# A change to a kernel

A Trainium2 kernel in raw Bass. Each change is traced through the code before it is run; then its result is given, and at the end why.

## The inputs

The reference program's inputs, by name, type and shape:

~~~text
L0_attn_x: float32 [4, 1024, 256]
L0_attn_norm_scale: float32 [256]
L0_attn_w_in: float32 [256, 1024]
L0_attn_conv_w: float32 [4, 1, 512]
L0_attn_conv_b: float32 [512]
L0_attn_A_log: float32 [512, 16]
L0_attn_D: float32 [512]
L0_attn_w_xproj: float32 [512, 48]
L0_attn_w_dt: float32 [16, 512]
L0_attn_b_dt: float32 [512]
L0_attn_w_out: float32 [512, 256]
L0_ffn_norm_weight: float32 [256]
L0_ffn_router_w: float32 [8, 256]
L0_ffn_sw1: float32 [256, 1024]
L0_ffn_sb1: float32 [1024]
L0_ffn_sw2: float32 [1024, 256]
L0_ffn_sb2: float32 [256]
L0_ffn_ew1: float32 [8, 256, 1024]
L0_ffn_eb1: float32 [8, 1024]
L0_ffn_ew2: float32 [8, 1024, 256]
L0_ffn_eb2: float32 [8, 256]
~~~

## The kernel

This version passes the check below. Parts that the changes do not touch are left out, as marked.

~~~python
from contextlib import ExitStack
import concourse.bass as bass
from concourse import mybir
ALU = mybir.AluOpType
ACT = mybir.ActivationFunctionType
F32 = mybir.dt.float32
I32 = mybir.dt.int32
U32 = mybir.dt.uint32
AX_X = mybir.AxisListType.X
ds = bass.ds
P = 128
TC = 512
NSUB = TC // P
class Chain:
    def __init__(self, eng, sem):
        self.eng, self.sem, self.before, self.n = eng, sem, 0, 0
    def start(self, before):
        self.before, self.n = before, 0
# ... lines 19 to 24 left out
def build(nc, x, norm_scale, w_in, conv_w, conv_b, A_log, D_skip, w_xproj, w_dt, b_dt, w_out,
          norm_weight, router_w, sw1, sb1, sw2, sb2, ew1, eb1, ew2, eb2, out):
    NB, L, D = x.shape
    T = NB * L
    NT = T // TC
    HALVES = L // TC
    NSUBS = T // P
    DI = w_in.shape[1] // 2
    CH = DI // P
    N = A_log.shape[1]
    R = w_dt.shape[0]
    K = conv_w.shape[0]
    DC = D // P
    E, H = eb1.shape
    HC = H // P
    O = ew2.shape[2]
    TOPK = 2
    MC = 2 * CH
# ... lines 43 to 66 left out
    with ExitStack() as whole:
        def sem(name):
            return whole.enter_context(nc.semaphore(name))
        def alloc(ctx):
            return lambda name, shape, dt=F32: ctx.enter_context(nc.sbuf_tensor(name, shape, dt))
        sb = alloc(whole)
        xall = sb("xall", [P, NSUBS, D])
        ident = sb("ident", [P, P])
# ... lines 75 to 85 left out
        psP = whole.enter_context(nc.psum_tensor("psP", [P, 2, TC], F32))
        def vec(name, i=0):
            a = vec_at[name] + i
            return vecs[:, a:a + 1]
# ... lines 90 to 100 left out
        xr = sb("xr", [P, NSUB, D])
        xnT = sb("xnT", [P, DC, TC])
        xraw = sb("xraw", [P, 2, CH, TC + K - 1])
        xs = sb("xs", [P, CH, TC])
        res = sb("res", [P, 2, CH, TC])
        delta = sb("delta", [P, 2, CH, TC])
        u = sb("u", [P, 2, CH, TC])
        spe = sb("spe", [P, CH, TC])
        spr = sb("spr", [P, CH, TC])
        proj = sb("proj", [R + 2 * N, TC])
        NX = 3
        X = sb("X", [P, NX, CH, TC])
# ... lines 113 to 171 left out
        gat = sb("gat", [P, 2, NSUB, TOPK, D])
# ... lines 173 to 175 left out
        fin = sb("fin", [P, 2, NSUB, D])
# ... lines 177 to 182 left out
        s_setup = sem("s_setup")
        s_ssq = sem("s_ssq")
        xr_ready = sem("xr_ready")
        p_full = sem("p_full")
        p_free = [sem(f"p_free{i}") for i in range(2)]
# ... lines 188 to 193 stand in the diff
        sp_link = sem("sp_link")
        delta_ready = sem("delta_ready")
        u_ready = sem("u_ready")
        bx_ready = sem("bx_ready")
        dA_ready = sem("dA_ready")
# ... lines 199 to 241 left out
        slots4_ready = sem("slots4_ready")
        gathered = [sem(f"gathered{i}") for i in range(2)]
        v4_ready = sem("v4_ready")
        sq4_ready = sem("sq4_ready")
        f_link = sem("f_link")
# ... lines 247 to 267 stand in the diff
            if not isinstance(count, int) or count > 0:
                eng.wait_ge(sem, count)
        def stage1_over(eng):
            for i in range(2):
                eng.wait_ge(p_free[i], NT * USES // 2)
        def stage3_over(eng):
            for i in range(2):
                eng.wait_ge(eo_out[i], 16 * (NBLK // 2))
# ... lines 276 to 278 left out
        SETUP = 3 + K * CH + CH + 1
        UBC = [len(range(i, N, NBC)) for i in range(NBC)]
        @block.gpsimd
        def _(pool):
            nc.gpsimd.memset(ident[:], 0.0).then_inc(s_const, 1)
            nc.gpsimd.memset(tri[:], 1.0).then_inc(s_const, 1)
            nc.gpsimd.memset(ones[:], 1.0).then_inc(s_const, 1)
            pool.wait_ge(s_const, 3)
            nc.gpsimd.affine_select(out=ident[:], in_=ident[:], compare_op=ALU.not_equal, fill=1.0, base=0,
# ... lines 288 to 304 stand in the diff
                pool.wait_ge(bc_here[n % NBC], tile_count(b, half, 16 * UBC[n % NBC], 16 * (n // NBC + 1)))
                after(pool, y_acc, tile_count(b, half, N, n - NX + 1 if n >= NX else 0))
# ... lines 307 to 320 stand in the diff
            nc.gpsimd.memset(base[:, 0, :], 0.0).then_inc(s_c2, 1)
            nc.gpsimd.iota(region[:], pattern=[[REGION, E]], base=0, channel_multiplier=0,
                           allow_small_or_imprecise_dtypes=True).then_inc(s_c2, 1)
            nc.gpsimd.iota(blk_no[:], pattern=[[1, NBLK]], base=0, channel_multiplier=0,
                           allow_small_or_imprecise_dtypes=True).then_inc(s_c2, 1)
            pool.wait_ge(s_c2, 5)
            nc.gpsimd.affine_select(out=lower[:], in_=lower[:], compare_op=ALU.is_gt, fill=0.0, base=0,
                                    pattern=[[1, E], [-1, E]], channel_multiplier=0).then_inc(s_c2, 1)
            def one_pass(k):
                pool.wait_ge(nrm_ready, k + 1)
                pool.wait_ge(slots_ready, k + 1)
                settled(pool)
                for j in range(TOPK):
                    for s in range(NSUB):
                        nc.gpsimd.indirect_dma_start(
                            out=rows_dram, out_offset=bass.IndirectOffsetOnAxis(ap=slots_now[:, j, s:s + 1], axis=0),
                            in_=nrm[:, s, :], in_offset=None).then_inc(scattered, 16)
            one_pass(0)
            with pool.Fori(1, NT) as k:
                one_pass(k)
            def gather(b, half):
                pool.wait_ge(slots4_ready, b * HALVES + (half + 1))
# ... lines 343 to 350 left out
            def one_pass(b):
                for half in range(HALVES):
                    gather(b, half)
            one_pass(0)
            with pool.Fori(1, NB) as b:
                one_pass(b)
        @block.sync
        def _(sp):
            sp.dma_start(xall[:], xt.rearrange("(t p) d -> p t d", p=P)).then_inc(s_x, 16)
            for name, src, n in vec_parts:
                sp.dma_start(vrows[vec_at[name]:vec_at[name] + n, :], src).then_inc(s_w1, 16)
            sp.dma_start(A_s[:], A_log.rearrange("(c p) n -> p c n", p=P)).then_inc(s_w1, 16)
            sp.dma_start(w_in_s[:], w_in.rearrange("(c p) n -> p c n", p=P)).then_inc(s_w1, 16)
            sp.dma_start(w_xp_s[:], w_xproj.rearrange("(c p) n -> p c n", p=P)).then_inc(s_w1, 16)
# ... lines 365 to 385 stand in the diff
            sp.dma_start(sw2_s[:], sw2.rearrange("(c p) n -> p c n", p=P)).then_inc(s_w2, 16)
            sp.dma_start(sb2_s[:], sb2.rearrange("(a n) -> a n", a=1).broadcast_to([P, O])).then_inc(s_w2, 16)
            for e in range(E):
                sp.dma_start(ew1_s[:, e], ew1[e].rearrange("(c p) n -> p c n", p=P)).then_inc(s_w3, 16)
                sp.dma_start(ew2_s[:, e], ew2[e].rearrange("(c p) n -> p c n", p=P)).then_inc(s_w3, 16)
            sp.wait_ge(s_c2, 6)
            for i in range(SPARE):
                sp.dma_start(rows_dram[E * REGION + i * P:E * REGION + (i + 1) * P, :], zero[:]).then_inc(zeroed, 16)
            sp.wait_ge(table_ready, 1)
            with sp.Fori(0, E) as e:
                row = sp.value_load(tail_row[0:1, ds(e, 1)], min_val=0, max_val=(E - 1) * REGION + T)
                sp.dma_start(rows_dram[ds(row, P), :], zero[:]).then_inc(zeroed, 16)
            sp.wait_ge(zeroed, 16 * (SPARE + E))
            sp.wait_ge(scattered, 16 * TOPK * NSUBS)
            sp.dma_start(eb2_s[:], eb2.rearrange("(a e) n -> a e n", a=1).broadcast_to([P, E, O])).then_inc(s_eb2, 16)
            def load_block(i, par):
                row = sp.value_load(block_row[0:1, ds(i, 1)], min_val=0, max_val=ROWS - P)
                sp.dma_start(xb[:, par, :], rows_dram[ds(row, P), :]).then_inc(xb_here[par], 16)
            def store_block(i, par):
                sp.wait_ge(eo_ready, i + 1)
                sp.dma_start(eo_dram[ds(i * P, P), :], eo[:, par, :]).then_inc(eo_out[par], 16)
            for i in range(2):
                load_block(i, i)
            def one_pass(t):
                for par in range(2):
                    sp.wait_ge(T_done, t * 2 + (par + 1))
                    load_block(t * 2 + (par + 2), par)
                    store_block(t * 2 + par, par)
# ... lines 414 to 418 left out
            def one_pass(b):
                for half in range(HALVES):
                    sp.wait_ge(fin_ready, b * HALVES + (half + 1))
                    sp.dma_start(ot.rearrange("(t p) d -> p t d", p=P)[:, ds(b * (HALVES * NSUB) + half * NSUB, NSUB), :],
                                 fin[:, half]).then_inc(out_done[half], 16)
            one_pass(0)
            with sp.Fori(1, NB) as b:
                one_pass(b)
            for half in range(HALVES):
                sp.wait_ge(out_done[half], 16 * NB)
        @block.scalar
        def _(act):
            act.wait_ge(s_x, 16)
            for t in range(NSUBS):
                ins = nc.scalar.activation(spe[:, 0, 0:D], xall[:, t, :], ACT.Square,
                                           accum_out=rstd1[:, t:t + 1]).then_inc(s_ssq, 1)
                act.wait_ge(s_ssq, t + 1)
            act.wait_ge(s_setup, 1)
            nc.scalar.activation(rstd1[:], rstd1[:], ACT.Sqrt).then_inc(s_ssq, 1)
            act.wait_ge(s_w1, W1_DMAS * 16)
            nc.scalar.activation(A_s[:], A_s[:], ACT.Exp).then_inc(s_ssq, 1)
# ... lines 440 to 479 stand in the diff
                v = n * CH + c
# ... lines 481 to 495 stand in the diff
                                 ACT.Copy).then_inc(rwT_ready, 1)
            def one_pass(k):
                act.wait_ge(v_ready, k * 2 + 1)
                nc.scalar.activation(sc[:, 1, :], sc[:, 0, :], ACT.Sqrt).then_inc(sq_ready, 1)
                act.wait_ge(x2_ready, k + 1)
                for s in range(NSUB):
                    nc.scalar.activation(junk[:], xall[:, k * NSUB + s, :], ACT.Square,
                                         accum_out=sc[:, 3, s:s + 1]).then_inc(ss_ready, 1)
                    act.wait_ge(ss_ready, k * NSUB + (s + 1))
                act.wait_ge(v_ready, k * 2 + 2)
                nc.scalar.activation(sc[:, 5, :], sc[:, 4, :], ACT.Sqrt).then_inc(sq_ready, 1)
                for d in range(DC):
                    act.wait_ge(tr_full, k * DC + (d + 1))
                    nc.scalar.activation(nT[:, d, :], psA[:, d, :], ACT.Copy,
                                         scale=vec("norm_weight", d)).then_inc(nT_ready, 1)
                act.wait_ge(logit_full, k + 1)
                nc.scalar.activation(prob[:], psA[:, 0, 0:NSUB * E].rearrange("p (s e) -> p s e", s=NSUB),
                                     ACT.Exp, scale=-1.0).then_inc(prob_ready, 1)
                for m in range(HC):
                    act.wait_ge(h_full, k * HC + (m + 1))
                    after(act, o_done, k * HC + max(m - 1, 0))
                    nc.scalar.activation(hT2[:, m % NH, :], psP[:, m % 2, :], ACT.Relu,
                                         bias=vec("sb1", m)).then_inc(relu_done, 1)
# ... lines 519 to 521 left out
            def scale_rows(i, par):
                act.wait_ge(T_done, i + 1)
                for d in range(DC):
                    ins = nc.scalar.activation(nTb[:, par, d, :], psP[:, 0, d * P:(d + 1) * P], ACT.Copy,
                                               scale=vec("norm_weight", d))
                ins.then_inc(nTb_ready, 1)
            def relu(i, par):
                act.wait_ge(hb_ready, i + 1)
                nc.scalar.activation(hT[:, par], hT[:, par], ACT.Relu).then_inc(hr_ready, 1)
            for i in range(2):
                scale_rows(i, i)
            def one_pass(t):
                for par in range(2):
                    relu(t * 2 + par, par)
                    scale_rows(t * 2 + (par + 2), par)
# ... lines 537 to 541 left out
            def one_pass(b):
                for half in range(HALVES):
                    act.wait_ge(v4_ready, b * HALVES + (half + 1))
                    nc.scalar.activation(scf[:, half, 1, :], scf[:, half, 0, :], ACT.Sqrt).then_inc(sq4_ready, 1)
            one_pass(0)
            with act.Fori(1, NB) as b:
                one_pass(b)
        @block.vector
        def _(dve):
            dve.wait_ge(s_ssq, NSUBS)
            nc.vector.tensor_scalar(rstd1[:], rstd1[:], 1.0 / D, 1e-5, ALU.mult, ALU.add).then_inc(s_setup, 1)
# ... lines 553 to 555 left out
            nc.vector.tensor_scalar(A_s[:], A_s[:], -1.0, None, ALU.mult).then_inc(s_setup, 1)
            dve.wait_ge(s_vecs, 1)
            for i in range(K * CH):
                nc.vector.tensor_scalar(convd[:, i, :], ident[:], vec("conv_w", i), None, ALU.mult).then_inc(s_setup, 1)
            for c in range(CH):
# ... lines 561 to 568 stand in the diff
                ins.then_inc(xr_ready, 1)
# ... lines 570 to 575 stand in the diff
                nc.vector.tensor_tensor_scan(X[:, n % NX, c, :], psA[:, c % 2, :], X[:, n % NX, c, :], start,
                                             ALU.mult, ALU.add).then_inc(scan_done, 1)
            def keep_state(b, half, n):
                dve.wait_ge(scan_done, tile_count(b, half, N * CH, (n + 1) * CH))
                nc.vector.tensor_copy(carry[:, :, n:n + 1], X[:, n % NX, :, TC - 1:TC]).then_inc(carry_done, 1)
            def output_step(b, half, n):
                dve.wait_ge(scan_done, tile_count(b, half, N * CH, (n + 1) * CH))
                if half == 0:
                    dve.wait_ge(carry_done, b * N + (n + 1))
                nc.vector.tensor_tensor(X[:, n % NX], X[:, n % NX],
                                        bc[:, n % NBC, 1:2, :].broadcast_to([P, CH, TC]),
                                        ALU.mult).then_inc(hc_ready, 1)
            def step(b, half, n):
                dve.wait_ge(bx_ready, tile_count(b, half, N, n + 1))
                if half and n == 0:
                    dve.wait_ge(carry_done, b * N + N)
                for c in range(CH):
                    scan(b, half, n, c)
                    if c == 0 and n and half == 0:
                        keep_state(b, half, n - 1)
                    if c == 1 and n:
# ... lines 597 to 626 stand in the diff
            link = Chain(dve, d_link)
            def tile2(k):
                rows = xall[:, ds(k * NSUB, NSUB), :]
                def row(s):
                    return xall[:, k * NSUB + s, :]
# ... lines 632 to 639 left out
                nc.vector.tensor_scalar(sc[:, 0, :], mv[:, :, 1], 1e-5, None, ALU.add).then_inc(v_ready, 1)
                dve.wait_ge(sq_ready, k * 2 + 1)
                link.done(nc.vector.reciprocal(sc[:, 2, :], sc[:, 1, :])).wait()
                for s in range(NSUB):
                    ins = nc.vector.tensor_scalar(row(s), row(s), mv[:, s, 0:1], sc[:, 2, s:s + 1],
                                                  ALU.subtract, ALU.mult)
                ins.then_inc(x2_ready, 1)
                dve.wait_ge(ss_ready, k * NSUB + NSUB)
                nc.vector.tensor_scalar(sc[:, 4, :], sc[:, 3, :], 1.0 / D, 1e-8, ALU.mult, ALU.add).then_inc(v_ready, 1)
# ... lines 649 to 657 left out
                link.done(nc.vector.tensor_scalar(prob[:], prob[:], 1.0, None, ALU.add)).wait()
# ... lines 659 to 663 left out
                link.done(nc.vector.tensor_tensor(cme[:], cme[:], lower[:].unsqueeze(1).broadcast_to([P, NSUB, E, E]),
                                                  ALU.mult)).wait()
                link.done(nc.vector.tensor_tensor(cmp[:], cmp[:], cme[:], ALU.add)).wait()
                link.done(nc.vector.tensor_reduce(rank[:], cmp[:], AX_X, ALU.add)).wait()
# ... lines 668 to 674 left out
                for s in range(NSUB):
                    link.done(nc.vector.tensor_tensor(base[:, s + 1, :], base[:, s, :],
                                                      psA[:, 1, (NSUB + s) * E:(NSUB + s + 1) * E], ALU.add)).wait()
                link.done(nc.vector.tensor_tensor(slot[:], base[:, 0:NSUB, :],
                                                  psA[:, 1, 0:NSUB * E].rearrange("p (s e) -> p s e", s=NSUB),
                                                  ALU.add)).wait()
# ... lines 681 to 686 left out
                link.done(nc.vector.tensor_reduce(picked[:], pick[:], AX_X, ALU.add)).wait()
                nc.vector.tensor_copy(slots_now[:], picked[:, TOPK:]).then_inc(slots_ready, 1)
                link.done(nc.vector.tensor_copy(rows_of[:, :, ds(k * NSUB, NSUB)], picked[:, TOPK:]))
                link.done(nc.vector.tensor_tensor(sc[:, 0, :], picked[:, 0], picked[:, 1], ALU.add)).wait()
                link.done(nc.vector.tensor_scalar(sc[:, 0, :], sc[:, 0, :], 1e-6, None, ALU.add)).wait()
                link.done(nc.vector.reciprocal(sc[:, 0, :], sc[:, 0, :])).wait()
                link.done(nc.vector.tensor_tensor(wts[:, :, ds(k * NSUB, NSUB)], picked[:, 0:TOPK],
                                                  sc[:, 0:1, :].broadcast_to([P, TOPK, NSUB]), ALU.mult)).wait()
                dve.wait_ge(o_done, k * HC + HC)
                nc.vector.tensor_tensor(rows, rows, psY[:, :, 0:O], ALU.add).then_inc(acc_done, 1)
            def one_pass(k):
                link.start(k * LINKS2)
                tile2(k)
                assert link.n == LINKS2, link.n
# ... lines 701 to 705 left out
            link.done(nc.vector.tensor_scalar(nblk[:], count, 1.0 / P, (P - 1) / (2.0 * P), ALU.mult, ALU.add)).wait()
# ... lines 707 to 731 left out
            link.done(nc.vector.tensor_tensor(past, past, shift[:, 2:3, :].broadcast_to(many), ALU.mult)).wait()
            link.done(nc.vector.tensor_reduce(shifts[:], past, AX_X, ALU.add)).wait()
# ... lines 734 to 742 left out
            def add_b1(i, par, e):
                dve.wait_ge(HT_done, i + 1)
                bias = vecs[:, ds(e * HC + vec_at["eb1"], HC)].unsqueeze(2).broadcast_to([P, HC, P])
                nc.vector.tensor_tensor(hT[:, par], psY[:, 0:2, :].rearrange("p a (c t) -> p (a c) t", t=P), bias,
                                        ALU.add).then_inc(hb_ready, 1)
            def add_b2(i, par, turn, e):
                dve.wait_ge(B_done, i + 1)
                after(dve, eo_out[par], turn * 16)
                nc.vector.tensor_tensor(eo[:, par, :], psP[:, 1, 0:O], eb2_s[:, e, :], ALU.add).then_inc(eo_ready, 1)
# ... lines 752 to 758 left out
            def one_pass(t):
                for par in range(2):
                    block3(t * 2 + par, par, t)
# ... lines 762 to 767 left out
            def hand_slots(b, half):
                nc.vector.tensor_copy(slots4[:, half], slots[:, :, ds(b * (HALVES * NSUB) + half * NSUB, NSUB)]).then_inc(
                    slots4_ready, 1)
            def tile4(b, half):
# ... lines 772 to 787 left out
                nc.vector.tensor_scalar(scf[:, half, 0, :], mvf[:, half, :, 1], 1e-5, None, ALU.add).then_inc(v4_ready, 1)
                dve.wait_ge(sq4_ready, b * HALVES + (half + 1))
# ... lines 790 to 796 left out
            for half in range(HALVES):
                hand_slots(0, half)
            def one_pass(b):
                link4.start(b * (HALVES * LINKS4))
                for half in range(HALVES):
                    tile4(b, half)
                    hand_slots(b + 1, half)
                assert link4.n == HALVES * LINKS4, link4.n
            one_pass(0)
            with dve.Fori(1, NB - 1) as b:
                one_pass(b)
            link4.start((NB - 1) * (HALVES * LINKS4))
            for half in range(HALVES):
                tile4(NB - 1, half)
        @block.tensor
        def _(pe):
            pe.wait_ge(s_const, 5)
# ... lines 814 to 842 stand in the diff
                    ins = nc.tensor.matmul(dst, convd[:, j * CH + c, :], xraw[:, half, c, j:j + TC],
# ... lines 844 to 861 stand in the diff
                    nc.tensor.matmul(psY[:, c, :], skipd[:, c, :], xs[:, c, :], start=True, stop=False)
            def add_state(b, half, n):
                pe.wait_ge(hc_ready, tile_count(b, half, N, n + 1))
                for c in range(CH):
                    ins = nc.tensor.matmul(psY[:, c, :], ident[:], X[:, n % NX, c, :],
                                           start=False, stop=(n == N - 1))
                ins.then_inc(y_acc, 1)
# ... lines 869 to 898 stand in the diff
                ins = nc.tensor.transpose(psA[:, 0, d * E:(d + 1) * E], rw[:, d * P:(d + 1) * P], ident[0:E, 0:E])
            ins.then_inc(rwT_full, 1)
            pe.wait_ge(rwT_ready, 1)
            def up(k, m):
                after(pe, relu_done, k * HC + max(m - 1, 0))
                for d in range(DC):
                    ins = nc.tensor.matmul(psP[:, m % 2, :], sw1_s[:, d, m * P:(m + 1) * P], nT[:, d, :],
                                           start=(d == 0), stop=(d == DC - 1))
                ins.then_inc(h_full, 1)
            def down(k, m):
                pe.wait_ge(relu_done, k * HC + (m + 1))
                if m == 0:
                    after(pe, acc_done, k)
                for s in range(NSUB):
                    ins = nc.tensor.matmul(psY[:, s, 0:O], hT2[:, m % NH, s * P:(s + 1) * P], sw2_s[:, m, :],
                                           start=(m == 0), stop=(m == HC - 1))
                ins.then_inc(o_done, 1)
            def positions(k):
# ... lines 917 to 921 left out
            def one_pass(k):
                pe.wait_ge(nrm_ready, k + 1)
                after(pe, slots_ready, k)
                for d in range(DC):
                    for s in range(NSUB):
                        ins = nc.tensor.transpose(psA[:, d, s * P:(s + 1) * P], nrm[:, s, d * P:(d + 1) * P], ident[:])
                    ins.then_inc(tr_full, 1)
                pe.wait_ge(nT_ready, k * DC + DC)
                for s in range(NSUB):
                    for d in range(DC):
                        ins = nc.tensor.matmul(psA[:, 0, s * E:(s + 1) * E], nT[:, d, s * P:(s + 1) * P], rwT[:, d, :],
                                               start=(d == 0), stop=(d == DC - 1))
                ins.then_inc(logit_full, 1)
                for m in range(HC):
                    up(k, m)
                    if m == HC // 2:
                        positions(k)
                    if m:
                        down(k, m - 1)
                down(k, HC - 1)
# ... lines 942 to 979 left out
            def one_pass(t):
                for par in range(2):
                    i = t * 2 + par
                    hidden_T(i, par)
                    expert_up(i + 1, 1 - par)
                    expert_down(i, par)
                    rows_T(i + 2, par, t + 1)
# ... lines 987 to 1012 left out
~~~

## The check

Each version is built for the chip and then run in the instruction-level simulator with its race detector on. The run must end, and the outputs must be finite and agree with the reference within bounds. A version can fail by a data race, a semaphore race, a deadlock, NaN or inf, wrong values, a read of memory that it has not written, or a refusal by the build. The simulator fills memory that was never written with NaN and refuses most reads of bytes that still belong to an earlier tile.

## Change 1, to the kernel above

~~~diff
--- before.py
+++ after.py
@@ -188,6 +188,9 @@
         xraw_ready = sem("xraw_ready")
         bcw_done = sem("bcw_done")
         bc_here = [sem(f"bc_here{i}") for i in range(NBC)]
+        xs_ready = sem("xs_ready")
+        res_ready = sem("res_ready")
+        r_ready = sem("r_ready")
         e_ready = sem("e_ready")
         l_ready = sem("l_ready")
         t1_ready = sem("t1_ready")
@@ -247,21 +250,31 @@
         fin_ready = sem("fin_ready")
         out_done = [sem(f"out_done{i}") for i in range(2)]
         block = whole.enter_context(nc.Block())
-        P_T, P_I, P_C, P_X, P_D, P_O = 0, DC, DC + MC, DC + MC + CH, DC + MC + CH + 1, DC + MC + 2 * CH + 1
-        USES = P_O + 2
+        ORDER = ([("T", d) for d in range(DC)] + [("I", m) for m in range(CH)] + [("C", c) for c in range(CH)]
+                 + [("I", CH), ("X", 0)] + [("D", c) for c in range(CH)]
+                 + [("I", m) for m in range(CH + 1, MC)] + [("O", 0), ("O", 1)])
+        USES = len(ORDER)
         assert USES % 2 == 1
-        def bank_of(half, pos):
-            return (half * USES + pos) % 2
-        def uses_before(b, half, pos):
-            return b * USES + (half * USES + pos) // 2
+        def place(half, use):
+            return half * USES + ORDER.index(use)
+        def skipped(b, half, use):
+            return 0 if isinstance(b, int) and b == 0 and half == 0 and use[0] != "O" else 1
+        def bank_of(half, use):
+            return place(half, use) % 2
+        def uses_before(b, half, use):
+            return b * USES + (place(half, use) // 2 - skipped(b, half, use))
         def tile_count(b, half, per, add=0):
             return b * (2 * per) + (half * per + add)
-        def pwait(eng, b, half, pos):
-            eng.wait_ge(p_full, tile_count(b, half, USES, pos + 1))
-            return psP[:, bank_of(half, pos), :]
-        def evacuated(eng, b, half, *positions):
-            for pos in positions:
-                eng.wait_ge(p_free[bank_of(half, pos)], uses_before(b, half, pos) + 1)
+        def pwait(eng, b, half, use):
+            eng.wait_ge(p_full, b * (2 * USES) + (place(half, use) + 1 - 2 * skipped(b, half, use)))
+            return psP[:, bank_of(half, use), :]
+        def evacuated(eng, b, half, *uses):
+            for use in uses:
+                eng.wait_ge(p_free[bank_of(half, use)], uses_before(b, half, use) + 1)
+        def following(b, half):
+            return (b, 1) if half == 0 else (b + 1, 0)
+        def previous(b, half):
+            return (b, 0) if half == 1 else (b - 1, 1)
         def settled(eng):
             eng.sem_inc(s_passed, 1)
         def after(eng, sem, count):
@@ -288,17 +301,17 @@
                                     pattern=[[-1, P]], channel_multiplier=1).then_inc(s_const, 1)
             nc.gpsimd.affine_select(out=tri[:], in_=tri[:], compare_op=ALU.is_gt, fill=0.0, base=0,
                                     pattern=[[1, P]], channel_multiplier=-1).then_inc(s_const, 1)
-            def softplus_sum(b, half):
-                dl, uu = delta[:, half], u[:, half]
+            def correct(b, half):
                 pool.wait_ge(t1_ready, tile_count(b, half, 1, 1))
                 pool.wait_ge(l_ready, tile_count(b, half, 1, 1))
-                nc.gpsimd.tensor_tensor(spe[:], spe[:], dl, ALU.subtract).then_inc(sp_link, 1)
-                nc.gpsimd.tensor_tensor(spr[:], spr[:], uu, ALU.add).then_inc(sp_link, 1)
-                pool.wait_ge(sp_link, tile_count(b, half, 2, 2))
-                nc.gpsimd.tensor_tensor(dl, spr[:], spe[:], ALU.add).then_inc(delta_ready, 1)
+                nc.gpsimd.tensor_tensor(spe[:], spe[:], delta[:, half], ALU.subtract).then_inc(sp_link, 1)
+            def softplus_sum(b, half):
+                pool.wait_ge(sp_link, tile_count(b, half, 1, 1))
+                pool.wait_ge(r_ready, tile_count(b, half, 1, 1))
+                nc.gpsimd.tensor_tensor(delta[:, half], spr[:], spe[:], ALU.add).then_inc(delta_ready, 1)
+            def input_scale(b, half):
                 pool.wait_ge(delta_ready, tile_count(b, half, 1, 1))
-                evacuated(pool, b, half, P_C + CH - 2, P_C + CH - 1)
-                nc.gpsimd.tensor_tensor(uu, dl, xs[:], ALU.mult).then_inc(u_ready, 1)
+                nc.gpsimd.tensor_tensor(u[:, half], delta[:, half], xs[:], ALU.mult).then_inc(u_ready, 1)
             def input_step(b, half, n):
                 if n == 0:
                     pool.wait_ge(u_ready, tile_count(b, half, 1, 1))
@@ -307,14 +320,21 @@
                 nc.gpsimd.tensor_tensor(X[:, n % NX], u[:, half],
                                         bc[:, n % NBC, 0:1, :].broadcast_to([P, CH, TC]),
                                         ALU.mult).then_inc(bx_ready, 1)
-            def one_pass(b):
+            def period(b, half, first=False, last=False):
+                for n in range(N):
+                    input_step(b, half, n)
+                if not last:
+                    for stage in (correct, softplus_sum, input_scale):
+                        stage(*following(b, half))
+            for stage in (correct, softplus_sum, input_scale):
+                stage(0, 0)
+            period(0, 0, first=True)
+            period(0, 1)
+            with pool.Fori(1, NB - 1) as b:
                 for half in range(HALVES):
-                    softplus_sum(b, half)
-                    for n in range(N):
-                        input_step(b, half, n)
-            one_pass(0)
-            with pool.Fori(1, NB) as b:
-                one_pass(b)
+                    period(b, half)
+            period(NB - 1, 0)
+            period(NB - 1, 1, last=True)
             stage1_over(pool)
             nc.gpsimd.memset(lower[:], 1.0).then_inc(s_c2, 1)
             nc.gpsimd.memset(zero[:], 0.0).then_inc(s_c2, 1)
@@ -365,21 +385,26 @@
             sp.dma_start(w_dt_s[:], w_dt).then_inc(s_w1, 16)
             sp.dma_start(w_out_s[:], w_out.rearrange("(c p) n -> p c n", p=P)).then_inc(s_w1, 16)
             def store_bc(b, half):
-                evacuated(sp, b, half, P_X)
+                evacuated(sp, b, half, ("X", 0))
                 sp.dma_start(bc_dram[half], proj[R:R + 2 * N, :]).then_inc(bcw_done, 16)
-                sp.wait_ge(bcw_done, tile_count(b, half, 16, 16))
             def load_bc(b, half, n):
                 after(sp, hc_ready, tile_count(b, half, N, n - NBC + 1 if n >= NBC else 0))
                 src = bc_dram[half].rearrange("(w n) t -> n w t", w=2)[n:n + 1]
                 sp.dma_start(bc[:, n % NBC], src.broadcast_to([P, 2, TC])).then_inc(bc_here[n % NBC], 16)
-            def one_pass(b):
+            def period(b, half, first=False, last=False):
+                sp.wait_ge(bcw_done, tile_count(b, half, 16, 16))
+                for n in range(N):
+                    load_bc(b, half, n)
+                    if n == 10 and not last:
+                        store_bc(*following(b, half))
+            store_bc(0, 0)
+            period(0, 0, first=True)
+            period(0, 1)
+            with sp.Fori(1, NB - 1) as b:
                 for half in range(HALVES):
-                    store_bc(b, half)
-                    for n in range(N):
-                        load_bc(b, half, n)
-            one_pass(0)
-            with sp.Fori(1, NB) as b:
-                one_pass(b)
+                    period(b, half)
+            period(NB - 1, 0)
+            period(NB - 1, 1, last=True)
             stage1_over(sp)
             sp.dma_start(rw[:], router_w).then_inc(s_w2, 16)
             sp.dma_start(sw1_s[:], sw1.rearrange("(c p) n -> p c n", p=P)).then_inc(s_w2, 16)
@@ -440,40 +465,56 @@
             act.wait_ge(s_vecT, 1)
             nc.scalar.activation(vecs[:], psP[:, 0, 0:NV], ACT.Copy).then_inc(s_vecs, 1)
             act.wait_ge(s_vecs, 1)
-            def prep(b, half):
-                for d in range(DC):
-                    src = pwait(act, b, half, P_T + d)
-                    nc.scalar.activation(xnT[:, d, :], src, ACT.Copy, scale=vec("norm_scale", d)).then_inc(
-                        p_free[bank_of(half, P_T + d)], 1)
-                for m in range(CH):
-                    src = pwait(act, b, half, P_I + m)
-                    nc.scalar.activation(xraw[:, half, m, K - 1:], src, ACT.Copy).then_inc(
-                        p_free[bank_of(half, P_I + m)], 1)
+            def read(b, half, use, out_, func, rows=P, **kw):
+                src = pwait(act, b, half, use)[0:rows, :]
+                nc.scalar.activation(out_, src, func, **kw).then_inc(p_free[bank_of(half, use)], 1)
+            def read_rows(b, half, d):
+                read(b, half, ("T", d), xnT[:, d, :], ACT.Copy, scale=vec("norm_scale", d))
+            def read_in(b, half, m):
+                if m < CH:
+                    read(b, half, ("I", m), xraw[:, half, m, K - 1:], ACT.Copy)
+                else:
+                    read(b, half, ("I", m), res[:, half, m - CH, :], ACT.Copy)
+            def halo(b, half):
                 if half == 1:
-                    evacuated(act, b, 1, P_I + CH - 2, P_I + CH - 1)
+                    evacuated(act, b, 1, ("I", CH - 2), ("I", CH - 1))
                     nc.scalar.activation(xraw[:, 1, :, 0:K - 1], xraw[:, 0, :, TC:TC + K - 1],
                                          ACT.Copy).then_inc(xraw_ready, 1)
-                for m in range(CH):
-                    src = pwait(act, b, half, P_I + CH + m)
-                    nc.scalar.activation(res[:, half, m, :], src, ACT.Silu).then_inc(
-                        p_free[bank_of(half, P_I + CH + m)], 1)
-                after(act, u_ready, tile_count(b, half, 1, 0))
-                for c in range(CH):
-                    src = pwait(act, b, half, P_C + c)
-                    nc.scalar.activation(xs[:, c, :], src, ACT.Silu, bias=vec("conv_b", c)).then_inc(
-                        p_free[bank_of(half, P_C + c)], 1)
-                src = pwait(act, b, half, P_X)
-                nc.scalar.activation(proj[:], src[0:R + 2 * N, :], ACT.Copy).then_inc(
-                    p_free[bank_of(half, P_X)], 1)
-                for c in range(CH):
-                    src = pwait(act, b, half, P_D + c)
-                    nc.scalar.activation(spe[:, c, :], src, ACT.Abs, bias=vec("b_dt", c))
-                    nc.scalar.activation(spr[:, c, :], src, ACT.Relu, bias=vec("b_dt", c)).then_inc(
-                        p_free[bank_of(half, P_D + c)], 1)
-                evacuated(act, b, half, P_D + CH - 2, P_D + CH - 1)
+            def read_conv(b, half, c):
+                if c == 0:
+                    after(act, u_ready, tile_count(b, half, 1, 0))
+                read(b, half, ("C", c), xs[:, c, :], ACT.Identity, bias=vec("conv_b", c))
+            def silu_xs(b, half):
+                evacuated(act, b, half, ("C", CH - 2), ("C", CH - 1))
+                nc.scalar.activation(xs[:], xs[:], ACT.Silu).then_inc(xs_ready, 1)
+            def silu_gate(b, half):
+                evacuated(act, b, half, ("I", MC - 2), ("I", MC - 1))
+                nc.scalar.activation(res[:, half], res[:, half], ACT.Silu).then_inc(res_ready, 1)
+            def read_proj(b, half):
+                read(b, half, ("X", 0), proj[:], ACT.Copy, rows=R + 2 * N)
+            def read_dt(b, half, c):
+                src = pwait(act, b, half, ("D", c))
+                nc.scalar.activation(spe[:, c, :], src, ACT.Abs, bias=vec("b_dt", c))
+                read(b, half, ("D", c), spr[:, c, :], ACT.Relu, bias=vec("b_dt", c))
+            def exp_ln(b, half):
+                evacuated(act, b, half, ("D", CH - 2), ("D", CH - 1))
                 nc.scalar.activation(spe[:], spe[:], ACT.Exp, scale=-1.0).then_inc(e_ready, 1)
                 act.wait_ge(e_ready, tile_count(b, half, 1, 1))
                 nc.scalar.activation(u[:, half], spe[:], ACT.Ln, bias=1.0).then_inc(l_ready, 1)
+            ACT_PARTS = {(1, 1): [(read_rows, 0)], (1, 3): [(read_rows, 1)],
+                         (2, 1): [(read_in, 0)], (2, 3): [(read_in, 1)],
+                         (3, 1): [(read_in, 2)], (3, 3): [(read_in, 3), (halo,)],
+                         (4, 3): [(read_conv, 0)], (5, 3): [(read_conv, 1)], (6, 3): [(read_conv, 2)],
+                         (7, 3): [(read_conv, 3), (silu_xs,)],
+                         (8, 3): [(read_in, 4)],
+                         (9, 3): [(read_proj,)],
+                         (10, 1): [(read_dt, 0)], (10, 3): [(read_dt, 1)],
+                         (11, 1): [(read_dt, 2)], (11, 3): [(read_dt, 3), (exp_ln,)],
+                         (12, 3): [(read_in, 5)], (13, 3): [(read_in, 6)],
+                         (14, 3): [(read_in, 7), (silu_gate,)]}
+            def prep_part(at, b, half):
+                for part, *which in ACT_PARTS.get(at, ()):
+                    part(b, half, *which)
             def decay(b, half, n, c):
                 if n == 0 and c == 0:
                     act.wait_ge(delta_ready, tile_count(b, half, 1, 1))
@@ -481,15 +522,21 @@
                 after(act, scan_done, tile_count(b, half, N * CH, v - 1 if v >= 2 else 0))
                 nc.scalar.activation(psA[:, c % 2, :], delta[:, half, c, :], ACT.Exp,
                                      scale=A_s[:, c, n:n + 1]).then_inc(dA_ready, 1)
-            def one_pass(b):
+            def period(b, half, first=False, last=False):
+                for n in range(N):
+                    for c in range(CH):
+                        decay(b, half, n, c)
+                        if not last:
+                            prep_part((n, c), *following(b, half))
+            for at in sorted(ACT_PARTS):
+                prep_part(at, 0, 0)
+            period(0, 0, first=True)
+            period(0, 1)
+            with act.Fori(1, NB - 1) as b:
                 for half in range(HALVES):
-                    prep(b, half)
-                    for n in range(N):
-                        for c in range(CH):
-                            decay(b, half, n, c)
-            one_pass(0)
-            with act.Fori(1, NB) as b:
-                one_pass(b)
+                    period(b, half)
+            period(NB - 1, 0)
+            period(NB - 1, 1, last=True)
             stage1_over(act)
             act.wait_ge(rwT_full, 1)
             nc.scalar.activation(rwT[:], psA[:, 0, 0:DC * E].rearrange("p (c e) -> p c e", c=DC),
@@ -561,8 +608,10 @@
                 nc.vector.tensor_scalar(skipd[:, c, :], ident[:], vec("D", c), None, ALU.mult).then_inc(s_setup, 1)
             nc.vector.memset(xraw[:, 0, :, 0:K - 1], 0.0).then_inc(s_setup, 1)
             dve.wait_ge(s_setup, SETUP)
-            def norm_rows(b, half, k):
-                after(dve, p_full, tile_count(b, half, USES, 0))
+            def norm_rows(b, half, before=None):
+                k = b * HALVES + half
+                if before:
+                    pwait(dve, *before, ("T", DC - 1))
                 for s in range(NSUB):
                     ins = nc.vector.tensor_scalar(xr[:, s, :], xall[:, k * NSUB + s, :],
                                                   rstd1[:, ds(k * NSUB + s, 1)], None, ALU.mult)
@@ -570,6 +619,9 @@
             def one_plus_e(b, half):
                 dve.wait_ge(e_ready, tile_count(b, half, 1, 1))
                 nc.vector.tensor_scalar(delta[:, half], spe[:], 1.0, -1.0, ALU.add, ALU.add).then_inc(t1_ready, 1)
+            def relu_plus_ln(b, half):
+                dve.wait_ge(l_ready, tile_count(b, half, 1, 1))
+                nc.vector.tensor_tensor(spr[:], spr[:], u[:, half], ALU.add).then_inc(r_ready, 1)
             def scan(b, half, n, c):
                 dve.wait_ge(dA_ready, tile_count(b, half, N * CH, n * CH + c + 1))
                 start = carry[:, c, n:n + 1] if half else 0.0
@@ -597,30 +649,42 @@
                         output_step(b, half, n - 1)
             def gate(b, half):
                 dve.wait_ge(y_acc, tile_count(b, half, N, N))
-                evacuated(dve, b, half, P_I + MC - 2, P_I + MC - 1)
+                dve.wait_ge(res_ready, tile_count(b, half, 1, 1))
                 nc.vector.tensor_tensor(res[:, half], psY[:], res[:, half], ALU.mult).then_inc(z_done, 1)
-            def residual(b, half, k):
+            def residual(b, half):
+                k = b * HALVES + half
                 for j in range(2):
-                    src = pwait(dve, b, half, P_O + j).rearrange("p (s d) -> p s d", s=2)
+                    src = pwait(dve, b, half, ("O", j)).rearrange("p (s d) -> p s d", s=2)
                     rows = xall[:, ds(k * NSUB + 2 * j, 2), :]
                     nc.vector.scalar_tensor_tensor(out=rows, in0=rows, scalar=2.0, in1=src,
                                                    op0=ALU.mult, op1=ALU.add).then_inc(
-                        p_free[bank_of(half, P_O + j)], 1)
-            def one_pass(b):
+                        p_free[bank_of(half, ("O", j))], 1)
+            def period(b, half, first=False, last=False):
+                if not last:
+                    norm_rows(*following(b, half), before=(b, half))
+                for n in range(N):
+                    step(b, half, n)
+                    if n == 2 and not first:
+                        residual(*previous(b, half))
+                    if n == 12 and not last:
+                        one_plus_e(*following(b, half))
+                    if n == 13 and not last:
+                        relu_plus_ln(*following(b, half))
+                if half == 0:
+                    keep_state(b, half, N - 1)
+                output_step(b, half, N - 1)
+                gate(b, half)
+            norm_rows(0, 0)
+            one_plus_e(0, 0)
+            relu_plus_ln(0, 0)
+            period(0, 0, first=True)
+            period(0, 1)
+            with dve.Fori(1, NB - 1) as b:
                 for half in range(HALVES):
-                    k = b * HALVES + half
-                    norm_rows(b, half, k)
-                    one_plus_e(b, half)
-                    for n in range(N):
-                        step(b, half, n)
-                    if half == 0:
-                        keep_state(b, half, N - 1)
-                    output_step(b, half, N - 1)
-                    gate(b, half)
-                    residual(b, half, k)
-            one_pass(0)
-            with dve.Fori(1, NB) as b:
-                one_pass(b)
+                    period(b, half)
+            period(NB - 1, 0)
+            period(NB - 1, 1, last=True)
+            residual(NB - 1, 1)
             stage1_over(dve)
             dve.wait_ge(s_c2, 6)
             dve.wait_ge(s_w2, 4 * 16)
@@ -814,29 +878,28 @@
             pe.wait_ge(s_w1, W1_DMAS * 16)
             nc.tensor.transpose(psP[0:P, 0, 0:NV], vrows[0:NV, :], ident[0:NV, 0:NV]).then_inc(s_vecT, 1)
             pe.wait_ge(s_setup, SETUP)
-            def fill(b, half, pos):
-                i = bank_of(half, pos)
-                after(pe, p_free[i], uses_before(b, half, pos))
+            def fill(b, half, use):
+                i = bank_of(half, use)
+                after(pe, p_free[i], uses_before(b, half, use))
                 return psP[:, i, :]
-            def transposes(b, half):
+            def transposes(b, half, d):
                 pe.wait_ge(xr_ready, tile_count(b, half, 1, 1))
-                for d in range(DC):
-                    dst = fill(b, half, P_T + d)
-                    for s in range(NSUB):
-                        ins = nc.tensor.transpose(dst[:, s * P:(s + 1) * P], xr[:, s, d * P:(d + 1) * P], ident[:])
-                    ins.then_inc(p_full, 1)
+                dst = fill(b, half, ("T", d))
+                for s in range(NSUB):
+                    ins = nc.tensor.transpose(dst[:, s * P:(s + 1) * P], xr[:, s, d * P:(d + 1) * P], ident[:])
+                ins.then_inc(p_full, 1)
             def in_proj(b, half, m):
-                dst = fill(b, half, P_I + m)
+                dst = fill(b, half, ("I", m))
                 if m == 0:
-                    evacuated(pe, b, half, P_T, P_T + 1)
+                    evacuated(pe, b, half, ("T", 0), ("T", 1))
                 for d in range(DC):
                     ins = nc.tensor.matmul(dst, w_in_s[:, d, m * P:(m + 1) * P], xnT[:, d, :],
                                            start=(d == 0), stop=(d == DC - 1))
                 ins.then_inc(p_full, 1)
             def conv(b, half, c):
-                dst = fill(b, half, P_C + c)
+                dst = fill(b, half, ("C", c))
                 if c == 0:
-                    evacuated(pe, b, half, P_I + CH - 2, P_I + CH - 1)
+                    evacuated(pe, b, half, ("I", CH - 2), ("I", CH - 1))
                 if half == 1 and c == 0:
                     pe.wait_ge(xraw_ready, b + 1)
                 for j in range(K):
@@ -844,18 +907,26 @@
                                            start=(j == 0), stop=(j == K - 1))
                 ins.then_inc(p_full, 1)
             def x_proj(b, half):
-                dst = fill(b, half, P_X)
-                evacuated(pe, b, half, P_C + CH - 2, P_C + CH - 1)
+                dst = fill(b, half, ("X", 0))
+                pe.wait_ge(xs_ready, tile_count(b, half, 1, 1))
                 for c in range(CH):
                     ins = nc.tensor.matmul(dst[0:R + 2 * N, :], w_xp_s[:, c, :], xs[:, c, :],
                                            start=(c == 0), stop=(c == CH - 1))
                 ins.then_inc(p_full, 1)
             def dt_proj(b, half, c):
-                dst = fill(b, half, P_D + c)
+                dst = fill(b, half, ("D", c))
                 if c == 0:
-                    evacuated(pe, b, half, P_X)
+                    evacuated(pe, b, half, ("X", 0))
                 nc.tensor.matmul(dst, w_dt_s[:, c * P:(c + 1) * P], proj[0:R, :],
                                  start=True, stop=True).then_inc(p_full, 1)
+            PE_PARTS = {0: [(transposes, 0), (transposes, 1)], 1: [(in_proj, 0), (in_proj, 1)],
+                        2: [(in_proj, 2), (in_proj, 3)], 3: [(conv, 0)], 4: [(conv, 1)], 5: [(conv, 2)],
+                        6: [(conv, 3)], 7: [(in_proj, 4)], 8: [(x_proj,)], 9: [(dt_proj, 0), (dt_proj, 1)],
+                        10: [(dt_proj, 2), (dt_proj, 3)], 11: [(in_proj, 5)], 12: [(in_proj, 6)],
+                        13: [(in_proj, 7)]}
+            def prep_part(n, b, half):
+                for part, *which in PE_PARTS.get(n, ()):
+                    part(b, half, *which)
             def skip(b, half):
                 after(pe, z_done, tile_count(b, half, 1, 0))
                 for c in range(CH):
@@ -869,30 +940,31 @@
             def out_proj(b, half):
                 pe.wait_ge(z_done, tile_count(b, half, 1, 1))
                 for j in range(2):
-                    dst = fill(b, half, P_O + j)
+                    dst = fill(b, half, ("O", j))
                     for i in range(2):
                         s = 2 * j + i
                         for c in range(CH):
                             ins = nc.tensor.matmul(dst[:, i * D:(i + 1) * D], res[:, half, c, s * P:(s + 1) * P],
                                                    w_out_s[:, c, :], start=(c == 0), stop=(c == CH - 1))
                     ins.then_inc(p_full, 1)
-            def one_pass(b):
+            def period(b, half, first=False, last=False):
+                skip(b, half)
+                if not first:
+                    out_proj(*previous(b, half))
+                for n in range(N):
+                    if not last:
+                        prep_part(n, *following(b, half))
+                    add_state(b, half, n)
+            for n in sorted(PE_PARTS):
+                prep_part(n, 0, 0)
+            period(0, 0, first=True)
+            period(0, 1)
+            with pe.Fori(1, NB - 1) as b:
                 for half in range(HALVES):
-                    transposes(b, half)
-                    for m in range(MC):
-                        in_proj(b, half, m)
-                    for c in range(CH):
-                        conv(b, half, c)
-                    x_proj(b, half)
-                    for c in range(CH):
-                        dt_proj(b, half, c)
-                    skip(b, half)
-                    for n in range(N):
-                        add_state(b, half, n)
-                    out_proj(b, half)
-            one_pass(0)
-            with pe.Fori(1, NB) as b:
-                one_pass(b)
+                    period(b, half)
+            period(NB - 1, 0)
+            period(NB - 1, 1, last=True)
+            out_proj(NB - 1, 1)
             stage1_over(pe)
             pe.wait_ge(s_w2, 4 * 16)
             for d in range(DC):
~~~

### Trace

1. Hunks in order.
 - Semaphores `xs_ready`, `res_ready`, `r_ready` are added.
 - `ORDER` replaces the fixed positions of psP; `bank_of`, `uses_before`, `pwait` and `evacuated` are rewritten, with `place`, `skipped`, `following` and `previous` added.
 - Pool: softplus is split into `correct`, `softplus_sum`, `input_scale`; touches spe, spr, delta, u, xs.
 - SP: `store_bc` of the next half moves to n == 10.
 - ACT: reads of psP are spread by `ACT_PARTS` among the decays; Silu is done in place on xs and res.
 - DVE: `norm_rows` leads, `relu_plus_ln` is new, `residual` runs for the previous half at n == 2.
 - PE: `PE_PARTS` spreads preparation; `out_proj` runs for the previous half at the start of a period.

2. Sizes. `ACT_PARTS` lists read_rows 0..1, read_in 0..7 and read_conv 0..3, so DC = 2, CH = 4, MC = 8. `ORDER` holds 2+4+4+2+4+3+2 = 21 uses, odd, so the assert holds. Places: T 0-1, I0-3 2-5, C 6-9, I4 10, X 11, D 12-15, I5-7 16-18, O 19-20. The scan step numbers reach 14 and `bc_dram` handling reaches n = 10, consistent with N = 16.

3. Does the PE issue in `ORDER`? `PE_PARTS` sorted gives T0 T1, I0 I1, I2 I3, C0..C3, I4, X, D0..D3, I5, I6, I7. That is places 0..18 in sequence. The prologue issues 19 fills for (0,0). Period (0,0) issues 19 for (0,1). Period (0,1) issues O0, O1 of (0,0), then the preparation of (1,0). In the stream, (0,1) holds positions 19..37, the O pair of (0,0) holds 38 and 39, and T0 of (1,0) is position 40.

4. Do the counts match? For T0 of (0,1), `pwait` gives 21+1-2 = 20, and position 19 is the twentieth fill: right. For T0 of (1,0) it gives 42+1-2 = 41: right. For O0 of (0,0), `skipped` returns 1 since `use[0] != "O"` is false, so the wait is 19+1-2 = 18, whereas the fill is the thirty-ninth. The wait of `residual(0, 0)` on `p_full` is therefore stale by 21. Whether anything else orders that read has to be followed.

5. Prologue, first trip. ACT walks `sorted(ACT_PARTS)` in the same use order as PE. `x_proj` waits `xs_ready` ≥ 1, given by `silu_xs` after C2 and C3 are evacuated. `exp_ln` puts Exp into spe and Ln into u[:, 0]. `one_plus_e` waits e_ready; `relu_plus_ln` waits l_ready; `correct` overwrites spe only after t1_ready and l_ready; `softplus_sum` waits sp_link and r_ready; `input_scale` waits delta_ready. u is overwritten by `input_scale` after r_ready has been met on the same Pool stream. Closed.

6. Period (0,0), the preparation of (0,1). ACT reads T0 after decay (1,1); PE issued it at n = 0. I0's fill needs T0 evacuated, then ACT reads it at (2,1). C0 needs I2 and I3, evacuated at (3,1) and (3,3), and is read at (4,3). D0 needs X, evacuated at (9,3), and is read at (10,1). I7 is filled at part 13 and read at (14,3). PE's `add_state(n)` between parts needs hc_ready n + 1, given in the next DVE step at c == 1, where the ACT decays it uses precede that step's c = 1 read. No cycle appears here. `read_conv` waits u_ready ≥ 1 before overwriting xs, and its C0 fill comes behind `skip(0, 0)` on PE. spe and spr are rewritten at (10,1), behind `delta_ready` ≥ 1 that decay (0,0) already waited for.

7. Fill of O0 for (0,0). `bank_of` gives 19 % 2 = 1, and `uses_before` gives 19//2 - 1 = 8. The last occupant of bank 1 is I7 of (0,1), place 39. Waiting for 8 does not cover it. However `silu_gate` at (14,3) waits for I6 and I7 to be evacuated before the decays of n = 15, on which the final scans, y_acc, `gate` and `z_done` depend; `out_proj` begins with `pe.wait_ge(z_done, ...)`. So bank 1, and likewise bank 0 for O1 (place 20), are free in fact. No overwrite results here.

8. Period (0,1): T0 of (1,0) on PE. `fill(1, 0, ("T", 0))` has bank 0 and waits p_free[0] ≥ 1*21 + (0 - 1) = 20. Increments available on bank 0: even places 0..18 of (0,0) give 10; even places 22..38 of (0,1) give 9; total 19. The twentieth is O1 of (0,0), given only by `residual(0, 0)` through `p_free[bank_of(half, ("O", j))]` with j = 1.

9. When does DVE reach that residual? In period (0,1) the text is `step(b, half, n)` and then `if n == 2 and not first: residual(*previous(b, half))`. So steps 0, 1 and 2 must complete first. In step 1, `scan(0, 1, 1, 2)` waits dA_ready ≥ 64 + 1*4 + 2 + 1 = 71.

10. What does ACT do by then? In period (0,1) it issues decays (0,0)..(0,3), (1,0), (1,1), bringing dA_ready to 64 + 6 = 70 at most. Next is `prep_part((1, 1), 1, 0)`, which is `read_rows(1, 0, 0)`, whose `pwait` needs p_full ≥ 41. PE has issued 19 + 19 + 2 = 40 fills. The forty-first is T0 of (1,0), the very fill held in step 8.

11. The cycle is: PE waits p_free[0] ≥ 20 from DVE; DVE waits dA_ready ≥ 71 from ACT; ACT waits p_full ≥ 41 from PE. Could another increment break it? p_free[0] is raised in the printed code only by `read` on ACT and `residual` on DVE; ACT has no pending read ahead of T0 of (1,0). decay (1,2) stands after the blocked wait in ACT's own stream. The stale wait of step 4 does not help, since DVE never reaches it. Each wait sits on a separate in-order instruction stream, so no timing escapes it.

12. Remaining places, briefly. SP blocks in `load_bc` on hc_ready and Pool on y_acc, both victims. `store_bc` at n = 10 waits X, evacuated at (9,3). `rows=R + 2 * N` is a slice of psP's partitions into proj of the same height. `halo` keeps its waits on I2 and I3. The wrong O counts would matter later, yet that point lies behind the stall.

13. Forecast: period (0,0) completes, and in period (0,1) PE, ACT and DVE hold one another in the cycle of step 11 on every schedule. The stale `p_full` count for O is a secondary fault that comes no earlier. A deadlock should be the first failure.

Verdict before the run: it deadlocks (chance of passing: 3 in 100).

### Result

The version deadlocked.

~~~text
DeadlockException: Deadlock detected!
simulate(): machine quiescent with 28 timeline(s) still parked — deadlock:
  core 0 I-134: parked on SemWait { wait: SyncWait { sync_type: semaphore, id: 130, ant_name: Some("y_acc"), wait_mode: sem_ge_imm, wait_value: Some(17), wait_reg: None }, receive_overhead_ns: 35 }
  core 0 I-1574: parked on SemWait { wait: SyncWait { sync_type: semaphore, id: 108, ant_name: Some("p_full"), wait_mode: sem_ge_imm, wait_value: Some(41), wait_reg: None }, receive_overhead_ns: 8 }
[cut]
~~~

## Trying a fix

Steps 8 to 11 found this cycle: the message's `p_full` 41 is ACT awaiting T0 of (1,0), and `y_acc` 17 is Pool's `input_step(0, 1, 3)`. `residual` must precede step 1. Step 4's O slots need PE's real positions, including the final pair after no preparation.

~~~diff
--- before.py
+++ after.py
@@ -276,4 +276,7 @@
         def previous(b, half):
             return (b, 0) if half == 1 else (b - 1, 1)
+        def out_use(b, half, j):
+            final = isinstance(b, int) and b == NB - 1 and half == 1
+            return (*following(b, half), ("T" if final else "O", j))
         def settled(eng):
             eng.sem_inc(s_passed, 1)
@@ -655,9 +658,9 @@
                 k = b * HALVES + half
                 for j in range(2):
-                    src = pwait(dve, b, half, ("O", j)).rearrange("p (s d) -> p s d", s=2)
+                    src = pwait(dve, *out_use(b, half, j)).rearrange("p (s d) -> p s d", s=2)
                     rows = xall[:, ds(k * NSUB + 2 * j, 2), :]
                     nc.vector.scalar_tensor_tensor(out=rows, in0=rows, scalar=2.0, in1=src,
                                                    op0=ALU.mult, op1=ALU.add).then_inc(
-                        p_free[bank_of(half, ("O", j))], 1)
+                        p_free[bank_of(*out_use(b, half, j)[1:])], 1)
             def period(b, half, first=False, last=False):
                 if not last:
@@ -665,5 +668,5 @@
                 for n in range(N):
                     step(b, half, n)
-                    if n == 2 and not first:
+                    if n == 0 and not first:
                         residual(*previous(b, half))
                     if n == 12 and not last:
@@ -941,5 +944,5 @@
                 pe.wait_ge(z_done, tile_count(b, half, 1, 1))
                 for j in range(2):
-                    dst = fill(b, half, ("O", j))
+                    dst = fill(*out_use(b, half, j))
                     for i in range(2):
                         s = 2 * j + i
~~~

After step 0, ACT has issued four decays and owes no preparation, so `residual` can free T0's bank. O0 of (0,0) now waits for 39 on `p_full` and fills bank 0 after 19 evacuations. The last pair takes the free T places of (NB, 0), giving 21 * NB evacuations per bank. The remaining part order recounts without a cycle. A register expression passing through `previous` and `following`, or a fault in a left-out line, is the remaining risk. Chance of passing: 85 in 100.

The patched version passed the check.

The run confirms that the move of `residual` and the new O counts together pass the check; neither was run alone, and nothing was run on a chip. By the code both are needed: with the counts alone the cycle of step 11 stays, and with the move alone `residual(0, 0)` waits only for 18 on `p_full`, which does not order its read after the O fills. The patch cures the fault and keeps the interleaving. DVE now waits for the O pair after step 0 instead of step 2. All printed uses of an O count on PE and DVE were mended.

## Why change 1 failed

The rule comes from the code: each engine's stream is in order, and a `wait_ge` holds everything behind it. A bank may therefore not be freed behind work that needs the reader of that bank's next fill to move on.

Before the change, `prep` stood ahead of all decays of its half, and DVE's `residual` closed the half before. No decay that `residual` needed stood behind ACT's read of the next T0.

The second fault has its own rule: a count must name the real position in the issue order, unless another wait already orders the use, as `z_done` does for PE's O fills in step 7. `out_proj(*previous(b, half))` is issued after the preparation of the following half, so O takes that half's slots, save for the last pair, which has no such preparation before it. `out_use` supplies both cases.

A chip would hang on the cycle too, since the printed code has no increment outside it that could break it. The Trainium skill's "Debugging Trainium Hangs" names unsatisfiable semaphore waits as a usual cause.

The trace in hindsight. Steps 8 to 11 decided it, and they hold.

Step 2 inferred N = 16 from the part tables, and the `y_acc` value in the message agrees. Step 12's "SP blocks in `load_bc` on hc_ready" rests on `NBC`, whose value is left out, and the printed part of the message does not show it.

Step 4's second fault is real in the code, but it lies behind the stall, so no run shows it alone. In the patched version the `p_full` waits of `residual(0, 0)` are 39 and 40, which match PE's thirty-ninth and fortieth fills.

To carry over. When work on a shared pair of PSUM banks is spread over several engines' loops, find for each fill the exact increment that completes its free count. Then check that the engine giving it does not first need something queued behind that fill or behind its reader.
